# A change to a kernel

A Trainium2 kernel in raw Bass. Each change is traced through the code before it is run; then its result is given, and at the end why.

## The inputs

From the reference program:

~~~python
kernel_name = 'mk_metaformer_d1_conv_nchw256_r2_1e14a9'
~~~

The reference program's inputs, by name, type and shape:

~~~text
x: float32 [32, 128, 56, 56]
L0_conv_w: float32 [128, 128, 3, 3]
L0_conv_b: float32 [128]
L0_conv_gamma: float32 [128]
L0_conv_beta: float32 [128]
L0_ffn_attention_mask: float32 [8, 1, 1, 2048]
L0_ffn_wr: float32 [128, 1]
L0_ffn_br: float32 [1]
L0_ffn_w1: float32 [128, 512]
L0_ffn_b1: float32 [512]
L0_ffn_w2: float32 [512, 128]
L0_ffn_b2: float32 [128]
~~~

## The kernel

This version passes the check below. Parts that the changes do not touch are left out, as marked.

~~~python
import numpy as np
import concourse.bass as bass
from concourse import mybir
from contextlib import ExitStack
C = 128
SIDE = 56
TOK = SIDE * SIDE
ROWS = 8
T = ROWS * SIDE
NCH = TOK // T
TAPS = 9
PAD = SIDE + 2
TILE = 112
NT = TOK // TILE
TPG = T // TILE
HID = 512
# ... lines 17 to 22 stand in the diff
SUB = C // CAND
SLEN = TOK // SUB
ROUNDS = 8
MR_ROWS, MR_COLS = 98, 32
EPS = 1e-5
# ... lines 28 to 35 stand in the diff
    t[:, K_ID:K_ID + C] = p == q
    t[:, K_CEN:K_CEN + C] = (p == q) - 1.0 / C
    t[:, K_CAND:K_CAND + CAND - 1] = p % CAND == q[:, 1:CAND]
    t[:, K_STRI:K_STRI + C] = p < q
# ... lines 40 to 46 stand in the diff
TRANSPOSE_AT = [1, 3, 4, 5, 9, 10, 11]
VAR_AT = 11
STAT_AT = 23
NORM_AT = [31, 39, 51, 54, 63, 72, 74]
# ... lines 51 to 54 left out
SCAN_AT = 68
OUT_AT = [25, 28, 31, 34, 38, 44, 49]
GATE_OUT_AT = 17
ROWS_AT = 24
# ... lines 59 to 72 stand in the diff
            return ctx.enter_context(nc.sbuf_tensor(name, shape, dt))
        def sem(name):
# ... lines 75 to 83 stand in the diff
        w2_c = sb("w2_c", [C, NB, C], f32)
        b1c = sb("b1c", [C, NB], f32)
        cols = sb("cols", [C, 8], f32)
        cb_c, gamma_c, beta_c, b2_c, wr_c, br_c = (cols[:, i:i + 1] for i in range(6))
        wsel_h = sb("wsel_h", [C, 2 * COLS], f16)
        wsel_l = sb("wsel_l", [C, 2 * COLS], f16)
        wr_s = sb("wr_s", [C, 1], f32)
        norms = sb("norms", [C, 2], f32)
        roots = sb("roots", [C, 2], f32)
        up = sb("up", [C, 2], f32)
        undo = sb("undo", [C, 2], f32)
        sm = sb("sm", [C, 32], f32)
        (bound, abs_sum, bn_ve, bn_r, mean_y, bias_d) = (sm[:, i:i + 1] for i in range(6))
        half = sm[:, 6:8]
# ... lines 98 to 103 stand in the diff
        neg_b = sb("neg_b", [C, 1], f32)
        cand0 = sb("cand0", [C, 1], f32)
        alpha = sb("alpha", [C, 1], f32)
# ... lines 107 to 129 stand in the diff
        rm = sb("rm", [TILE, 2, NT], f32)
# ... lines 131 to 141 stand in the diff
        cnt_c = sb("cnt_c", [C, 1], f16)
        cand_sel = sb("cand_sel", [C, CAND - 1], f16)
# ... lines 144 to 156 stand in the diff
        squares_ready = sem("squares_ready")
        squares_summed = sem("squares_summed")
        bound_ready = sem("bound_ready")
        bound_rooted = sem("bound_rooted")
        cw_centred = sem("cw_centred")
        abs_summed = sem("abs_summed")
        cw_signed = sem("cw_signed")
        cw_transposed = sem("cw_transposed")
        tables_ready = sem("tables_ready")
        var_bn_ready = sem("var_bn_ready")
# ... lines 167 to 181 stand in the diff
        x1_ready = sem("x1_ready")
        transposed = sem("transposed")
        stats_taken = sem("stats_taken")
        stat_step = sem("stat_step")
# ... lines 186 to 213 left out
        gate_in = [sem(f"gate_in{part}") for part in range(2)]
# ... lines 215 to 221 left out
        def wait_count(eng, semaphore, value):
            if not (isinstance(value, int) and value <= 0):
                eng.wait_ge(semaphore, value)
        def pairs(eng, body, first, last, lo, hi):
            for n in range(lo, first):
                body(n, n % 2)
            turns = (last - first) // 2
            with eng.Fori(0, turns) as k:
                body(k * 2 + first, first % 2)
# ... lines 231 to 236 stand in the diff
            return not is_int(n) or low <= n < high
        def cut(t, c, size=T):
            return t[:, c * size:(c + 1) * size]
        LOW_PART_AT = [p + 1 for p in NORM_AT]
        def due(table, shift, n, b, pos):
            steps = [table] if is_int(table) else table
# ... lines 243 to 247 left out
        def done(table, shift, n, pos):
            steps = [table] if is_int(table) else table
            if is_int(n):
                return sum((m - shift) * POS + p < n * POS + pos for m in range(n_img) for p in steps)
# ... lines 252 to 266 stand in the diff
                sp.dma_start(cols[:, i:i + 1], p.rearrange("(c a) -> c a", a=1)).then_inc(params_in, 16)
            sp.dma_start(wr_c, wr_in).then_inc(params_in, 16)
            sp.dma_start(br_c, br_in.rearrange("(a n) -> a n", a=1).to_broadcast([C, 1])).then_inc(params_in, 16)
# ... lines 270 to 294 stand in the diff
                sp.dma_start(out_v[bass.ds(n * C, C), PART[part]], yo[b][:, PART[part]]).then_inc(out_saved[b], 16)
            def phase2(n, b):
                if has(n + 2, 2):
                    sp.wait_ge(base_ready, n * NCH + HALF)
                    load_x(n + 2, b, 0)
                    load_y(n + 2, b, 0)
                if has(n - 1):
                    sp.wait_ge(gate_ready, n)
                    sp.dma_start(g_dram[bass.ds(n - 1, 1), :].rearrange("a (r t) -> (a r) t", t=MR_COLS),
                                 mk[:, 5, :]).then_inc(gate_saved, 16)
                if has(n + 1):
                    sp.wait_ge(rms_ready, n + 2)
# ... lines 307 to 309 left out
                if has(n):
                    sp.wait_ge(w_taken, n + 1)
                    for part in range(2):
                        count = min(NQ, NCH - part * NQ)
                        sp.dma_start(w_dram[bass.ds(n, 1), part * NQ * T:(part * NQ + count) * T]
                                     .rearrange("a (c t) -> (a c) t", t=T),
                                     wrow[part:part + (count - 1) * COLS + 1:COLS, :]).then_inc(w_saved, 16)
                    sp.wait_ge(w_saved, (n + 1) * 32)
# ... lines 318 to 320 left out
                    sp.dma_start(wk[:, :], w_n.rearrange("a (r t) -> (a r) t", t=MR_COLS)).then_inc(w_mask_in, 16)
                if has(n + 2, 2):
                    sp.wait_ge(base_ready, (n + 1) * NCH)
                    load_x(n + 2, b, 1)
                    load_y(n + 2, b, 1)
                if has(n - 1):
                    store(n - 1, 1 - b, 0)
                    store(n - 1, 1 - b, 1)
            pairs(sp, phase2, *P2, -2, n_img + 1)
            for b in range(2):
                sp.wait_ge(out_saved[b], 32 * (n_img // 2))
# ... lines 332 to 342 stand in the diff
                pool.wait_ge(relu_ready, n * NCH + c + 1)
                nc.gpsimd.tensor_tensor(cut(xb[b], c), cut(xb[b], c), zr[(b + c) % 2][:, :],
                                        ALU.add).then_inc(x1_ready, 1)
            def low_part(n, b, c):
                pool.wait_ge(th_ready, n * NCH + c + 1)
                nc.gpsimd.tensor_tensor(cut(tl, c), tr[(b + c) % 2][:, :], cut(th, c),
                                        ALU.subtract).then_inc(tl_ready, 1)
            def add_base(m, b, c):
# ... lines 351 to 353 left out
                nc.gpsimd.tensor_tensor(cut(yo[b], c), cut(yo[b], c), cut(base[b], c),
                                        ALU.add).then_inc(out_ready, 1)
            def phase2(n, b):
# ... lines 357 to 363 stand in the diff
                    for m, mb, c in due(LOW_PART_AT, 1, n, b, pos):
                        if has(m - 1):
                            pool.wait_ge(h_done, ((m - 1) * NCH + c + 1) * NB)
                            pool.wait_ge(w_done, m)
                        low_part(m, mb, c)
                    for m, mb, c in due([p + 1 for p in OUT_AT], -1, n, b, pos):
                        add_base(m, mb, c)
            pairs(pool, phase2, *P2, -2, n_img + 1)
# ... lines 372 to 410 stand in the diff
                    slot, j = divmod(pos, 2 * NB)
                    if j < NB and has(n):
                        g = n * NCH + slot
# ... lines 414 to 416 left out
                        nc.scalar.activation(hs[(b + slot) % 2][:, j, :], ps[:, H_BANK + j, 0:T],
                                             ACT.Gelu_apprx_tanh, bias=b1c[:, j:j + 1],
                                             scale=undo[:, 1:2]).then_inc(h_ready, 1)
# ... lines 420 to 432 left out
                    for m, mb, _ in due(GATE_OUT_AT, -1, n, b, pos):
# ... lines 434 to 436 left out
                        for part in range(2):
                            act.dma_start(gate_all[:, PART[part]], g_dram[bass.ds(m, 1), PART[part]]
                                          .to_broadcast([C, (HALF, NCH - HALF)[part] * T])).then_inc(gate_in[part], 16)
                    for m, mb, c in due(RELU_AT, 2, n, b, pos):
                        if c in (0, HALF):
                            act.wait_ge(xy_in[mb][c // HALF], (m - mb) * 16 + 32)
                        wait_count(act, x1_ready, m * NCH + c - 1)
                        nc.scalar.activation(zr[(mb + c) % 2][:, :], cut(y16[mb], c), ACT.Relu,
                                             bias=bn_t[:, :], scale=bn_s[:, :]).then_inc(relu_ready, 1)
                    for m, mb, c in due(LOW_PART_AT, 1, n, b, pos):
# ... lines 447 to 450 left out
                        nc.scalar.activation(cut(th, c), tr[(mb + c) % 2][:, :], ACT.Copy).then_inc(th_ready, 1)
            pairs(act, phase2, *P2, -2, n_img + 1)
        @block.vector
        def _(dve):
            done = [0]
            def link(ins):
                done[0] += 1
                ins.then_inc(prep, 1)
                dve.wait_ge(prep, done[0])
# ... lines 460 to 479 stand in the diff
            cw3 = cw.rearrange("o (i t) -> o i t", t=TAPS)
            cwc3 = cwc.rearrange("o (i t) -> o i t", t=TAPS)
            for t in range(TAPS):
# ... lines 483 to 505 stand in the diff
            V.memset(half, 0.5)
# ... lines 507 to 517 stand in the diff
            link(V.tensor_scalar(undo[:, :], undo[:, :], 1.0 / W_TOP, None, ALU.mult))
            link(V.reciprocal(up[:, :], undo[:, :]))
            V.tensor_scalar(undo[:, :], undo[:, :], 1.0 / T_SCALE, None, ALU.mult)
            V.tensor_scalar(w1_s[:, :], w1_f, up[:, 1:2], None, ALU.mult)
            link(V.tensor_scalar(wr_s[:, :], wr_c, up[:, 0:1], None, ALU.mult))
# ... lines 523 to 527 left out
            link(V.scalar_tensor_tensor(lo_c, br_c, -1.0, br_c, ALU.mult, ALU.max))
            link(V.tensor_tensor(bound, roots[:, 0:1], lo_c, ALU.add))
            link(V.tensor_scalar(bound.bitcast(i32), bound.bitcast(i32), 0x7F800000, None, ALU.bitwise_and))
            link(V.tensor_scalar(neg_b[:, :], bound, -2.0, None, ALU.mult))
            for r in range(ROUNDS):
                last = V.tensor_scalar(steps[:, r:r + 1], neg_b[:, :], -2.0 / CAND ** (r + 1), None, ALU.mult)
# ... lines 534 to 543 stand in the diff
            link(V.tensor_scalar(bn_ve, bn_mv[:, 1:2], alpha[:, :], alpha[:, :], ALU.mult, ALU.mult))
            V.tensor_scalar(bn_ve, bn_ve, EPS, None, ALU.add).then_inc(var_bn_ready, 1)
            link(V.tensor_tensor(bias_d, cb_c, mean_y, ALU.subtract))
            dve.wait_ge(bn_rooted, 1)
            link(V.tensor_tensor(bn_r, bn_r, gamma_c, ALU.mult))
            V.tensor_tensor(bn_s[:, :], bn_r, alpha[:, :], ALU.mult).then_inc(coef_ready, 1)
            V.scalar_tensor_tensor(bn_t[:, :], bias_d, bn_r, beta_c, ALU.mult, ALU.add).then_inc(coef_ready, 1)
            def tile_stats(m, c):
                dve.wait_ge(transposed, m * NCH + c + 1)
                for i in range(TPG):
                    last = V.bn_stats(st[:, c * TPG + i, :], ps[0:TILE, BC0 + c % 2, i * C:(i + 1) * C])
                last.then_inc(stats_taken, 1)
# ... lines 556 to 560 left out
            def token_variance(m):
# ... lines 562 to 567 left out
                V.tensor_scalar(ve_c, var_c, 1.0 / C / T_SCALE ** 2, EPS / T_SCALE ** 2, ALU.mult,
                                ALU.add).then_inc(var_ready, 1)
            def mean_over_std(m):
                dve.wait_ge(rstd_ready, m + 1)
                V.scalar_tensor_tensor(rm[:, 1, :], mean2, 0.5, rm[:, 0, :], ALU.mult, ALU.mult).then_inc(mr_ready, 1)
            def split_stats(m):
# ... lines 574 to 578 left out
                V.tensor_tensor(rms[:, 2, :, :], rrest[:, :, :], rms[:, 1, :, :], ALU.subtract).then_inc(rms_ready, 1)
            def scale_tokens(m, b, c):
# ... lines 581 to 583 left out
                V.tensor_tensor(ur[ring][:, :], cut(xb[b], c), ps[:, BC0, 0:T], ALU.mult).then_inc(u_ready, 1)
            def centre_tokens(m, b, c):
# ... lines 586 to 591 left out
                V.tensor_tensor(tr[ring][:, :], ur[ring][:, :], ps[:, BC1, 0:T], ALU.subtract).then_inc(t_ready, 1)
            def token_base(m, b, c):
# ... lines 594 to 598 left out
                V.scalar_tensor_tensor(cut(base[b], c), tr[ring][:, :], 1.0 / T_SCALE, cut(xb[b], c), ALU.mult,
                                       ALU.add).then_inc(base_ready, 1)
            def take_router(n):
# ... lines 602 to 604 left out
                V.tensor_scalar(wrow[:, :], ps[:, T_BANK, 0:T], undo[:, 0:1], br_c,
                                ALU.mult, ALU.add).then_inc(w_taken, 1)
            SEARCH_STEPS = 3 * ROUNDS - 1
            def count_above(n, r):
# ... lines 609 to 612 left out
                with nc.allow_low_precision(reason="integers up to SLEN"):
                    V.tensor_scalar(junk[:, :], wse[:, :], cand0[:, :] if r == 0 else cand_c, None, ALU.is_ge,
                                    ALU.add, accum_out=cnt_c[:, :]).then_inc(part_counts, 1)
            def choose(n, r):
                dve.wait_ge(counts_summed, n * ROUNDS + r + 1)
                V.tensor_scalar(reached[:, :], cnt_ps, float(TOP), None, ALU.is_ge, ALU.add,
                                accum_out=idx_c).then_inc(search_step, 1)
            def raise_end(n, r):
                dve.wait_ge(search_step, n * SEARCH_STEPS + 3 * r + 1)
                V.tensor_scalar(lo_c, idx_c, steps[:, r:r + 1], neg_b[:, :] if r == 0 else lo_c,
                                ALU.mult, ALU.add).then_inc(search_step, 1)
            def next_candidate(n, r):
                dve.wait_ge(search_step, n * SEARCH_STEPS + 3 * r + 2)
                if r + 1 < ROUNDS:
                    V.tensor_scalar(cand_c, lo_c, candc[:, r + 1:r + 2], None, ALU.add).then_inc(search_step, 1)
# ... lines 628 to 632 left out
            def find_ties(n):
# ... lines 634 to 639 left out
                V.tensor_reduce(rowe_c[R, :], ties, AX.X, ALU.add).then_inc(ties_ready, 1)
# ... lines 641 to 644 left out
            def gates(n):
# ... lines 646 to 653 left out
                V.tensor_tensor(gate, chosen, wk[:, :], ALU.mult).then_inc(gate_ready, 1)
            def apply_gate(m, b, c):
                g = m * NCH + c
                dve.wait_ge(gate_in[c // HALF], (m + 1) * 16)
                dve.wait_ge(y_taken, g + 1)
                V.tensor_tensor(cut(yo[b], c), cut(yo[b], c), cut(gate_all, c), ALU.mult).then_inc(gated, 1)
# ... lines 660 to 697 left out
                            find_ties(m)
            for n in range(-1, n_img + 1):
                phase2(n, n % 2)
# ... lines 701 to 742 stand in the diff
                wait_count(pe, t_ready if c % 2 else u_ready, done(NORM_AT, 1, n, pos))
                if c > 1:
                    pe.wait_ge(stats_taken, m * NCH + c - 1)
                for i in range(TPG):
                    lo = c * T + i * TILE
                    last = nc.tensor.transpose(ps[0:TILE, BC0 + c % 2, i * C:(i + 1) * C], xb[b][:, lo:lo + TILE], ident)
                last.then_inc(transposed, 1)
            def router(n, b, part):
# ... lines 751 to 754 left out
                for i, (w, t) in enumerate(((wsel_h, th), (wsel_h, tl), (wsel_l, th))):
                    for q, c in enumerate(chunks):
                        last = M(ps[q * COLS:(q + 1) * COLS, T_BANK, 0:T], w[:, COLS - part:2 * COLS - part], cut(t, c),
                                 start=part == 0 and i == 0, stop=c + NQ >= NCH and i == 2)
                if part == 1:
                    last.then_inc(w_done, 1)
            def rows_of_stats(m, n, pos):
                pe.wait_ge(mr_ready, m + 1)
                wait_count(pe, u_ready, done(NORM_AT, 1, n, pos))
                for q in range(2):
                    last = nc.tensor.transpose(ps[0:NT, BC0, q * C:q * C + TILE], rm[:, q, :],
                                               ident[0:TILE, 0:TILE])
                last.then_inc(stat_rows, 1)
            def spread_stats(m, b, c, n, pos):
# ... lines 769 to 772 left out
                wait_count(pe, stats_taken, done(TRANSPOSE_AT, 1, n, pos + 1))
                wait_count(pe, rms_ready, done(STAT_AT, 1, n, pos + 1))
                M(ps[:, BC0, 0:T], ones_b[0:PIECES, :], cut(rows[0:PIECES, :], c), start=True, stop=True).then_inc(bc_stats, 1)
                wait_count(pe, t_ready, g)
                M(ps[:, BC1, 0:T], ones_b[32:32 + PIECES, :], cut(rows[32:32 + PIECES, :], c), start=True, stop=True).then_inc(bc_stats, 1)
            def hidden(n, b, c, j):
# ... lines 779 to 782 left out
                bank = ps[:, H_BANK + j, 0:T]
# ... lines 784 to 786 left out
                M(bank, w1_l[:, blk], cut(th, c), start=False, stop=True).then_inc(h_done, 1)
            def output(n, b, c, j):
# ... lines 789 to 791 left out
                first, final = j == 0, j == NB - 1
                bank = ps[:, Y_BANK, 0:T]
                pe.wait_ge(h_ready, g * NB + j + 1)
                last = M(bank, w2_c[:, j, :], hs[(b + c) % 2][:, j, :], start=first, stop=final)
                if j == NB - 1:
                    last.then_inc(y_done, 1)
# ... lines 798 to 803 left out
            def transpose_ties(n):
# ... lines 805 to 808 left out
                M(off_ps, kt[R, K_STRI:K_STRI + MR_ROWS], rowe_c[R, :], start=False, stop=True).then_inc(ties_t, 1)
# ... lines 810 to 856 left out
~~~

## The check

Each version is built for the chip and then run in the instruction-level simulator with its race detector on. The run must end, and the outputs must be finite and agree with the reference within bounds. A version can fail by a data race, a semaphore race, a deadlock, NaN or inf, wrong values, a read of memory that it has not written, or a refusal by the build. The simulator fills memory that was never written with NaN and refuses most reads of bytes that still belong to an earlier tile.

## Change 1, to the kernel above

~~~diff
--- before.py
+++ after.py
@@ -17,6 +17,10 @@
 NB = HID // C
 TOP = max(1, int(0.5 * TOK)) - 1
 HALF = (NCH + 1) // 2
+PACK = 3072.0
+MEAN_FROM = 2
+MEAN_SLOT = 2
+V_RING = 3
 CAND = 16
 COLS = 32
 NQ = C // COLS
@@ -28,8 +32,8 @@
 PIECES = 3
 T_SCALE = 1024.0
 W_TOP = 2.0 ** 14
-K_ID, K_CEN, K_STRI, K_TRIU, K_ONES, K_CAND, K_CIDX, K_MHALF, K_END = (
-    0, 128, 256, 384, 416, 544, 560, 561, 561 + NT)
+K_ID, K_CEN, K_STRI, K_TRIU, K_ONES, K_CAND, K_CIDX, K_MHALF, K_MSEL, K_END = (
+    0, 128, 256, 384, 416, 544, 560, 561, 561 + NT, 561 + NT + 2 * COLS)
 def constants():
     t = np.zeros((C, K_END), np.float32)
     p, q = np.arange(C)[:, None], np.arange(C)[None, :]
@@ -40,7 +44,8 @@
     t[:, K_TRIU:K_TRIU + MR_COLS] = p <= q[:, :MR_COLS]
     t[:, K_ONES:K_ONES + C] = 1.0
     t[:, K_CIDX] = np.arange(C) % CAND
-    t[:, K_MHALF:K_END] = -0.5
+    t[:, K_MHALF:K_MSEL] = -0.5
+    t[:, K_MSEL + COLS] = 1.0 / C
     return t
 POS = 2 * NB * NCH
 RELU_AT = [9, 10, 21, 29, 34, 42, 50]
@@ -59,14 +64,16 @@
 def block_kernel(nc, consts, x_in, cw_in, cb_in, gamma_in, beta_in, wr_in, br_in, w1_in, b1_in,
                  w2_in, b2_in, out, n_img):
     f32, f32r = mybir.dt.float32, mybir.dt.float32r
-    bf16, f16, i32 = mybir.dt.bfloat16, mybir.dt.float16, mybir.dt.int32
+    bf16, f16, i32, i16 = mybir.dt.bfloat16, mybir.dt.float16, mybir.dt.int32, mybir.dt.int16
+    NP = n_img // 2
     ALU = mybir.AluOpType
     ACT = mybir.ActivationFunctionType
     AX = mybir.AxisListType
     x_v = x_in.rearrange("b c h w -> (b c) (h w)")
     out_v = out.rearrange("b c h w -> (b c) (h w)")
-    y_dram = nc.dram_tensor("y_int", [n_img * C, TOK], f16).ap()
+    y_dram = [nc.dram_tensor(f"y_int{b}", [NP * C, TOK], (f16, i16)[b]).ap() for b in range(2)]
     g_dram = nc.dram_tensor("gate_row", [n_img, TOK], f32).ap()
+    m_dram = nc.dram_tensor("mean_row", [n_img, TOK], f32).ap()
     w_dram = nc.dram_tensor("w_row", [n_img, TOK], f32).ap()
     with ExitStack() as ctx:
         def sb(name, shape, dt):
@@ -75,9 +82,8 @@
             return ctx.enter_context(nc.semaphore(name))
         kt = sb("kt", [C, K_END], f32)
         ident = kt[:, K_ID:K_ID + C]
-        centre_r = sb("centre_r", [C, C], f32r)
         ones_b = sb("ones_b", [C, C], bf16)
-        cwT = sb("cwT", [C, TAPS, C], bf16)
+        cwT = sb("cwT", [C, TAPS, C], f32r)
         w1_h = sb("w1_h", [C, HID], f16)
         w1_l = sb("w1_l", [C, HID], f16)
         w1_s = sb("w1_s", [C, HID], f32)
@@ -98,6 +104,8 @@
         squares = sm[:, 8:10]
         wmean = sm[:, 16:16 + TAPS]
         bn_mv = sm[:, 26:28]
+        bn_early, bn_late, bn_apart = sm[:, 10:12], sm[:, 12:14], sm[:, 14:15]
+        EARLY = n_img - 2
         ident_b = sb("ident_b", [C, C], bf16)
         steps = sb("steps", [C, ROUNDS], f32)
         candc = sb("candc", [C, ROUNDS], f32)
@@ -107,23 +115,23 @@
         bn_s = sb("bn_s", [C, 1], f32)
         bn_t = sb("bn_t", [C, 1], f32)
         xb = [sb(f"xb{b}", [C, TOK], f32) for b in range(2)]
-        y16 = [sb(f"y16{b}", [C, TOK], f16) for b in range(2)]
+        y16 = [sb("y16a", [C, TOK], f16), sb("y16b", [C, TOK], i16)]
         base = [sb(f"base{b}", [C, TOK], f32) for b in range(2)]
         yo = [sb(f"yo{b}", [C, TOK], f32) for b in range(2)]
         th = sb("th", [C, TOK], f16)
         tl = sb("tl", [C, TOK], f16)
-        sg = [yo[b][:, 0:PAD * PAD // 2].bitcast(bf16).rearrange("p (r w) -> p r w", w=PAD) for b in range(2)]
-        bnst = base[0][:, 0:n_img * NCH * 6].rearrange("p (g s) -> p g s", s=6)
-        xh = [sb(f"xh{b}", [C, T], f32r) for b in range(2)]
-        xl = [sb(f"xl{b}", [C, T], f32r) for b in range(2)]
+        packs = [sb(f"packs{b}", [C, PAD * PAD], f32r) for b in range(2)]
+        pk = [t[:, :].rearrange("p (r w) -> p r w", w=PAD) for t in packs]
+        sgn = [[sb(f"sgn{b}{k}", [C, T], bf16) for k in range(2)] for b in range(2)]
         zr = [sb(f"zr{b}", [C, T], f32) for b in range(2)]
         ur = [sb(f"ur{b}", [C, T], f32) for b in range(2)]
         tr = [sb(f"tr{b}", [C, T], f32) for b in range(2)]
         hs = [sb(f"hs{b}", [C, NB, T], f32) for b in range(2)]
         cw, cwc = (o[:, TOK - C * TAPS:TOK] for o in yo)
-        cwa = base[1][:, 0:C * TAPS]
-        cws = base[1][:, C * TAPS:C * TAPS * 3 // 2].bitcast(bf16).rearrange("o (t i) -> o t i", i=C)
-        w1_f = base[1][:, 2 * C * TAPS:2 * C * TAPS + HID]
+        cwa = th[:, 0:2 * C * TAPS].bitcast(f32)
+        cws = tl[:, 0:C * TAPS].bitcast(bf16).rearrange("o (t i) -> o t i", i=C)
+        w1_f = tl[:, C * TAPS:C * TAPS + 2 * HID].bitcast(f32)
+        xs = [xb[0], xb[1], base[0], base[1]]
         rows = sb("rows", [C, TOK], bf16)
         st = sb("st", [TILE, NT, 6], f32)
         stw = sb("stw", [TILE, 6, NT], f32)
@@ -131,11 +139,13 @@
         rms = sb("rms", [NT, PIECES, 2, TILE], bf16)
         rrest = sb("rrest", [NT, 2, TILE], f32)
         wrow = sb("wrow", [C, T], f32)
+        mrow = ur
         wse = sb("wse", [C, SLEN], f32)
         junk = sb("junk", [C, SLEN], bf16)
         wk = sb("wk", [MR_ROWS, MR_COLS], f32)
         mk = sb("mk", [MR_ROWS, 8, MR_COLS], f32)
         gate_all = sb("gate_all", [C, TOK], f32)
+        bnst = gate_all[:, 0:n_img * NCH * 6].rearrange("p (g s) -> p g s", s=6)
         et = sb("et", [MR_COLS, MR_ROWS], f32)
         srch = sb("srch", [C, 8], f32)
         lo_c, cand_c, rowg_c, rowe_c, off_c, idx_c = (srch[:, i:i + 1] for i in range(6))
@@ -144,13 +154,12 @@
         reached = sb("reached", [C, CAND - 1], f32)
         ps = ctx.enter_context(nc.psum_tensor("ps", [C, 8, 512], f32))
         H_BANK, Y_BANK, T_BANK, BC0, BC1 = 0, 4, 5, 6, 7
-        CEN_BANK, CONV_BANK = 0, 2
+        V_BANK, CEN_BANK, MEAN_BANK = 0, 3, 6
         ties_sb = mk[:, 2, :]
         cnt_ps = ps[:, T_BANK, 0:CAND - 1]
         off_ps = ps[0:MR_ROWS, T_BANK, T:T + 1]
         cw_loaded = sem("cw_loaded")
         kt_loaded = sem("kt_loaded")
-        x0_begun = sem("x0_begun")
         params_in = sem("params_in")
         prep = sem("prep")
         prep_pool = sem("prep_pool")
@@ -167,15 +176,22 @@
         bn_rooted = sem("bn_rooted")
         cw_ready = sem("cw_ready")
         border_clear = sem("border_clear")
-        x_in_s = [sem(f"x_in{b}") for b in range(2)]
-        xh_ready = sem("xh_ready")
-        split_ready = sem("split_ready")
+        x_in_s = [[sem(f"x_in{b}_{part}") for part in range(2)] for b in range(2)]
+        packed = sem("packed")
+        scaled = sem("scaled")
+        high_taken = sem("high_taken")
+        decoded = sem("decoded")
+        mean_done = sem("mean_done")
+        mean_copied = sem("mean_copied")
+        mean_saved = sem("mean_saved")
+        mean_in = [sem(f"mean_in{b}") for b in range(4)]
+        levelled = sem("levelled")
+        levelled_last = sem("levelled_last")
         centred = sem("centred")
         signed = sem("signed")
         conv_done = sem("conv_done")
-        y_copied = sem("y_copied")
         bn_taken = sem("bn_taken")
-        y_saved = [sem(f"y_saved{b}") for b in range(2)]
+        y_saved = [sem(f"y_saved{part}") for part in range(2)]
         coef_ready = sem("coef_ready")
         xy_in = [[sem(f"xy_in{b}_{part}") for part in range(2)] for b in range(2)]
         relu_ready = sem("relu_ready")
@@ -231,6 +247,32 @@
                 body(k * 2 + (first + 1), (first + 1) % 2)
             for n in range(first + 2 * turns, hi):
                 body(n, n % 2)
+        def signs_upto(q, c, k):
+            return q * 2 * NCH + 2 * c + 2 - k
+        def by_mean(q, c):
+            return q >= MEAN_FROM and c < HALF
+        def centres_upto(q, c, k):
+            if q < MEAN_FROM:
+                return signs_upto(q, c, k)
+            return MEAN_FROM * 2 * NCH + (q - MEAN_FROM) * 2 * (NCH - HALF) + 2 * (c - HALF) + 2 - k
+        def centred_before(q, c):
+            if c > (HALF if q >= MEAN_FROM else 0):
+                return q, c - 1
+            return q - 1, NCH - 1
+        FIRST_CENTRES = ([(0, 4)], [(0, 5)], [(0, 6)], [(1, 0)], [(1, 1), (1, 2)], [(1, 3), (1, 4)], [(1, 5), (1, 6)])
+        FIRST_SIGNS = ([(0, 2), (0, 3)], [(0, 4)], [(0, 5)], [(0, 6)], [(1, 0)], [(1, 1), (1, 2)], [(1, 3), (1, 4)])
+        def centres_at(p, c):
+            if p == 0:
+                return FIRST_CENTRES[c]
+            return [(p + 1, c)] if p + 1 < NP and not by_mean(p + 1, c) else []
+        def signs_at(p, c):
+            if p == 0:
+                return FIRST_SIGNS[c]
+            if c == 0:
+                return [(1, 5), (1, 6)] if p == 1 else [(p, NCH - 1)]
+            return [(p + 1, c - 1)] if p + 1 < NP else []
+        def mean_cut(n, c):
+            return cut(yo[n % 2], c) if n % 4 > 1 else hs[n % 2][:, c, :]
         def is_int(n):
             return isinstance(n, int)
         def has(n, low=0, high=n_img):
@@ -252,15 +294,17 @@
             return (n + shift) * len(steps) + (sum(p < pos for p in steps) - sum(p - POS >= pos for p in steps))
         MASK_STEPS = 5
         PART = (slice(0, HALF * T), slice(HALF * T, TOK))
-        P1 = (1, n_img - 1)
         P2 = (3, n_img - 3)
         block = ctx.enter_context(nc.Block())
         @block.sync
         def _(sp):
             sp.dma_start(cw, cw_in.rearrange("o i h w -> o (i h w)")).then_inc(cw_loaded, 16)
-            sp.dma_start(xb[0][:, 0:HALF * T], x_v[0:C, 0:HALF * T]).then_inc(x0_begun, 16)
-            sp.dma_start(xb[0][:, HALF * T:TOK], x_v[0:C, HALF * T:TOK]).then_inc(x_in_s[0], 16)
-            sp.dma_start(xb[1][:, :], x_v[C:2 * C, :]).then_inc(x_in_s[1], 16)
+            def load_pair(q, part):
+                for n in (2 * q, 2 * q + 1):
+                    sp.dma_start(xs[n % 4][:, PART[part]], x_v[n * C:(n + 1) * C, PART[part]]
+                                 ).then_inc(x_in_s[q % 2][part], 16)
+            for part in range(2):
+                load_pair(0, part)
             sp.dma_start(w1_f, w1_in).then_inc(params_in, 16)
             sp.dma_start(w2_c[:, :, :], w2_in.rearrange("(n p) d -> p n d", p=C)).then_inc(params_in, 16)
             for i, p in enumerate((cb_in, gamma_in, beta_in, b2_in)):
@@ -270,25 +314,60 @@
             for j in range(NB):
                 sp.dma_start(b1c[:, j:j + 1], b1_in[j * C:(j + 1) * C].rearrange("(c a) -> c a", a=1)
                              ).then_inc(params_in, 16)
+            for part in range(2):
+                load_pair(1, part)
             def load_x(n, b, part):
                 sp.dma_start(xb[b][:, PART[part]], x_v[bass.ds(n * C, C), PART[part]]).then_inc(xy_in[b][part], 16)
             def load_y(n, b, part):
-                sp.dma_start(y16[b][:, PART[part]], y_dram[bass.ds(n * C, C), PART[part]]
+                sp.dma_start(y16[b][:, PART[part]], y_dram[b][bass.ds((n - b) * (C // 2), C), PART[part]]
                              ).then_inc(xy_in[b][part], 16)
-            def phase1(n, b):
-                sp.wait_ge(split_ready, (n + 1) * NCH)
-                if has(n + 2):
-                    sp.dma_start(xb[b][:, :], x_v[bass.ds((n + 2) * C, C), :]).then_inc(x_in_s[b], 16)
+            def save_mean(n):
+                done = n - 2 * MEAN_FROM
+                sp.wait_ge(mean_copied, done + 1)
+                sp.dma_start(m_dram[n:n + 1, 0:HALF * T].rearrange("a (c t) -> (a c) t", t=T),
+                             mrow[n % 2][0:(HALF - 1) * COLS + 1:COLS, :]).then_inc(mean_saved, 16)
+                sp.wait_ge(mean_saved, (done + 1) * 16)
+                if n // 2 >= MEAN_FROM + 2:
+                    sp.wait_ge(levelled, (n // 2 - MEAN_FROM - 1) * 2 * (HALF - 1))
+                    sp.wait_ge(levelled_last, (n // 2 - MEAN_FROM - 1) * 2)
+                if n % 4 > 1:
+                    sp.dma_start(yo[n % 2][:, 0:HALF * T], m_dram[n:n + 1, 0:HALF * T].to_broadcast([C, HALF * T])
+                                 ).then_inc(mean_in[n % 4], 16)
                 else:
-                    for part in range(2):
-                        load_x(n + 2 - n_img, b, part)
-                sp.wait_ge(y_copied, (n + 1) * NCH)
-                sp.dma_start(y_dram[bass.ds(n * C, C), :], y16[b][:, :]).then_inc(y_saved[b], 16)
-            pairs(sp, phase1, 1, n_img - 2, 0, n_img)
-            for b in range(2):
-                sp.wait_ge(y_saved[b], 16 * (n_img // 2))
-                sp.wait_ge(bn_taken, (n_img - 1 + b) * NCH)
-                for part in range(2):
+                    sp.dma_start(hs[n % 2][:, :, :].rearrange("p c t -> p (c t)"), m_dram[n:n + 1, 0:HALF * T]
+                                 .to_broadcast([C, HALF * T])).then_inc(mean_in[n % 4], 16)
+            def store_y(p, part):
+                sp.wait_ge(decoded, p * NCH + (HALF, NCH)[part])
+                for b in range(2):
+                    sp.dma_start(y_dram[b][p * C:(p + 1) * C, PART[part]], y16[b][:, PART[part]]
+                                 ).then_inc(y_saved[part], 16)
+            def phase1(p):
+                if p + 2 <= NP:
+                    sp.wait_ge(signed, (p + 1) * 2 * NCH)
+                    if p + 2 < NP:
+                        load_pair(p + 2, 1)
+                    else:
+                        for b in range(2):
+                            for part in range(2):
+                                load_x(b, b, part)
+                if p:
+                    store_y(p - 1, 1)
+                if MEAN_FROM <= p + 2 < NP:
+                    for n in (2 * p + 4, 2 * p + 5):
+                        save_mean(n)
+                store_y(p, 0)
+                if p + 3 < NP:
+                    sp.wait_ge(signed, (p + 1) * 2 * NCH + 2 * HALF)
+                    load_pair(p + 3, 0)
+            sp.wait_ge(signed, 2 * HALF)
+            load_pair(2, 0)
+            for p in range(NP):
+                phase1(p)
+            store_y(NP - 1, 1)
+            for part in range(2):
+                sp.wait_ge(y_saved[part], 32 * NP)
+                sp.wait_ge(bn_taken, (NP - 1) * 2 * NCH + 2 * (HALF, NCH)[part])
+                for b in range(2):
                     load_y(b, b, part)
             def store(n, b, part):
                 sp.wait_ge(out_ready, n * NCH + (HALF, NCH)[part])
@@ -332,11 +411,36 @@
         @block.gpsimd
         def _(pool):
             for b in range(2):
-                nc.gpsimd.memset(sg[b], 0.0).then_inc(border_clear, 1)
+                nc.gpsimd.memset(packs[b][:, :].bitcast(f32), 0.0).then_inc(border_clear, 1)
             nc.gpsimd.memset(wsel_h[:, :], 0.0).then_inc(prep_pool, 1)
             nc.gpsimd.memset(wsel_l[:, :], 0.0).then_inc(prep_pool, 1)
-            pool.wait_ge(bound_ready, 1)
-            nc.gpsimd.tensor_tensor(roots[:, :], norms[:, :], half, ALU.pow).then_inc(bound_rooted, 1)
+            def level(n, c):
+                q = n // 2
+                if c == 0:
+                    pool.wait_ge(mean_in[n % 4], 16 * ((q - MEAN_FROM) // 2 + 1))
+                x_c = cut(xs[n % 4], c)
+                nc.gpsimd.tensor_tensor(x_c, x_c, mean_cut(n, c), ALU.subtract).then_inc(levelled, 1)
+            def pack(q, c):
+                if c == 0:
+                    pool.wait_ge(border_clear, 2)
+                    if q > 1:
+                        pool.wait_ge(conv_done, (q - 1) * NCH)
+                pool.wait_ge(signed, signs_upto(q, c, 0))
+                pool.wait_ge(scaled, q * NCH + c + 1)
+                first, second = (sgn[k][(q * NCH + c) % 2][:, :].rearrange("p (r w) -> p r w", w=SIDE) for k in range(2))
+                nc.gpsimd.tensor_tensor(pk[q % 2][:, 1 + c * ROWS:1 + (c + 1) * ROWS, 1:1 + SIDE], second, first,
+                                        ALU.add).then_inc(packed, 1)
+            for q in range(NP):
+                for c in range(NCH):
+                    if q >= MEAN_FROM and c < HALF - 1:
+                        for k in (1, 0):
+                            level(2 * q + k, c)
+                    if c:
+                        pack(q, c - 1)
+                pack(q, NCH - 1)
+                if q == 2:
+                    pool.wait_ge(bound_ready, 1)
+                    nc.gpsimd.tensor_tensor(roots[:, :], norms[:, :], half, ALU.pow).then_inc(bound_rooted, 1)
             pool.wait_ge(var_bn_ready, 1)
             nc.gpsimd.tensor_tensor(bn_r, bn_ve, kt[:, K_MHALF:K_MHALF + 1], ALU.pow).then_inc(bn_rooted, 1)
             def residual(n, b, c):
@@ -357,7 +461,7 @@
                 for pos in range(POS):
                     for m, mb, _ in due(VAR_AT + 1, 1, n, b, pos):
                         pool.wait_ge(var_ready, m + 1)
-                        nc.gpsimd.tensor_tensor(rm[:, 0, :], stw[:, 5, :], kt[0:TILE, K_MHALF:K_END],
+                        nc.gpsimd.tensor_tensor(rm[:, 0, :], stw[:, 5, :], kt[0:TILE, K_MHALF:K_MSEL],
                                                 ALU.pow).then_inc(rstd_ready, 1)
                     for m, mb, c in due(RELU_AT, 2, n, b, pos):
                         residual(m, mb, c)
@@ -372,39 +476,48 @@
         @block.scalar
         def _(act):
             act.dma_start(kt[:, :], consts).then_inc(kt_loaded, 16)
+            def sign(q, c):
+                for k in (1, 0):
+                    n = 2 * q + k
+                    if by_mean(q, c):
+                        if c < HALF - 1:
+                            act.wait_ge(levelled, (q - MEAN_FROM) * 2 * (HALF - 1) + 2 * c + 2 - k)
+                        else:
+                            act.wait_ge(levelled_last, (q - MEAN_FROM) * 2 + 2 - k)
+                        z = cut(xs[n % 4], c)
+                    else:
+                        act.wait_ge(centred, centres_upto(q, c, k))
+                        z = ps[:, CEN_BANK + k, 0:T]
+                    chunk = q * NCH + c
+                    wait_count(act, packed, chunk - 1)
+                    nc.scalar.activation(sgn[k][chunk % 2][:, :], z, ACT.Sign).then_inc(signed, 1)
+                act.wait_ge(signed, signs_upto(q, c, 1))
+                nc.scalar.activation(sgn[1][chunk % 2][:, :], sgn[1][chunk % 2][:, :], ACT.Copy,
+                                     scale=PACK).then_inc(scaled, 1)
+            for c in range(2):
+                sign(0, c)
             act.wait_ge(cw_centred, 1)
-            nc.scalar.activation(cwa, cwc, ACT.Abs, accum_out=abs_sum).then_inc(abs_summed, 1)
             nc.scalar.activation(cws, cwc.rearrange("o (i t) -> o t i", t=TAPS),
                                  ACT.Sign).then_inc(cw_signed, 1)
             for t in range(TAPS):
                 act.wait_ge(cw_transposed, t + 1)
-                nc.scalar.activation(cwT[:, t, :], ps[:, t % 2, 0:C // 2].bitcast(bf16),
+                nc.scalar.activation(cwT[:, t, :], ps[:, V_BANK + t % 2, 0:C // 2].bitcast(bf16),
                                      ACT.Copy).then_inc(cw_ready, 1)
-            def sign(n, b, c):
-                g = n * NCH + c
-                act.wait_ge(centred, g + 1)
-                if c == 0:
-                    if has(n - 2):
-                        act.wait_ge(conv_done, (n - 1) * NCH)
-                    if is_int(n) and n < 2:
-                        act.wait_ge(border_clear, n + 1)
-                bank = CEN_BANK + (b + c) % 2
-                nc.scalar.activation(sg[b][:, 1 + c * ROWS:1 + (c + 1) * ROWS, 1:1 + SIDE],
-                                     ps[:, bank, 0:T].rearrange("p (r w) -> p r w", w=SIDE),
-                                     ACT.Sign).then_inc(signed, 1)
-            for c in range(NCH):
-                sign(0, 0, c)
-            def phase1(n, b):
+            def take_high(p, c):
+                chunk = p * NCH + c
+                act.wait_ge(conv_done, chunk + 1)
+                if p:
+                    act.wait_ge(y_saved[c // HALF], p * 32)
+                    act.wait_ge(bn_taken, (p - 1) * 2 * NCH + 2 * c + 2)
+                nc.scalar.activation(cut(y16[1], c), ps[:, V_BANK + chunk % V_RING, 0:T], ACT.Copy,
+                                     scale=1.0 / PACK).then_inc(high_taken, 1)
+            for p in range(NP):
                 for c in range(NCH):
-                    act.wait_ge(conv_done, n * NCH + c + 1)
-                    if c == 0 and has(n - 2):
-                        act.wait_ge(y_saved[b], (n - b) * 8)
-                        act.wait_ge(bn_taken, (n - 1) * NCH)
-                    nc.scalar.activation(cut(y16[b], c), ps[:, CONV_BANK + (b + c) % 2, 0:T],
-                                         ACT.Copy).then_inc(y_copied, 1)
-                    if has(n + 1):
-                        sign(n + 1, 1 - b, c)
-            pairs(act, phase1, 3, n_img - 1, 0, n_img)
+                    for q, d in signs_at(p, c):
+                        sign(q, d)
+                    take_high(p, c)
+                if p == 0:
+                    nc.scalar.activation(cwa, cwc, ACT.Abs, accum_out=abs_sum).then_inc(abs_summed, 1)
             act.wait_ge(coef_ready, 2)
             def phase2(n, b):
                 for pos in range(POS):
@@ -460,20 +573,6 @@
             V = nc.vector
             dve.wait_ge(kt_loaded, 16)
             V.tensor_copy(ident_b[:, :], ident).then_inc(tables_ready, 1)
-            V.tensor_copy(centre_r[:, :], kt[:, K_CEN:K_CEN + C]).then_inc(tables_ready, 1)
-            def split(n, b, c):
-                g = n * NCH + c
-                if is_int(n) and n == 0:
-                    if c in (0, HALF):
-                        dve.wait_ge(x_in_s[0] if c else x0_begun, 16)
-                elif c == 0:
-                    dve.wait_ge(x_in_s[b], (n - b) * 8 + 16)
-                wait_count(dve, centred, g - 1)
-                V.tensor_copy(xh[(b + c) % 2][:, :], cut(xb[b], c)).then_inc(xh_ready, 1)
-            def split_low(n, b, c):
-                dve.wait_ge(xh_ready, n * NCH + c + 1)
-                V.tensor_tensor(xl[(b + c) % 2][:, :], cut(xb[b], c), xh[(b + c) % 2][:, :].bitcast(f32),
-                                ALU.subtract).then_inc(split_ready, 1)
             dve.wait_ge(cw_loaded, 16)
             link(V.tensor_reduce(wmean, cw.rearrange("o (i t) -> o t i", t=TAPS), AX.X, ALU.add))
             link(V.tensor_scalar(wmean, wmean, 1.0 / C, None, ALU.mult))
@@ -483,23 +582,47 @@
                 last = V.tensor_scalar(cwc3[:, :, t], cw3[:, :, t], wmean[:, t:t + 1], -1.0, ALU.subtract, ALU.max)
             link(last)
             V.tensor_scalar(cwc, cwc, 1.0, None, ALU.min).then_inc(cw_centred, 1)
-            for c in range(NCH):
-                split(0, 0, c)
-                split_low(0, 0, c)
-            def batch_stats(n, b, c):
-                g = n * NCH + c
-                dve.wait_ge(y_copied, g + 1)
-                V.bn_stats(bnst[:, bass.ds(g, 1), :], cut(y16[b], c)).then_inc(bn_taken, 1)
-            def phase1(n, b):
+            def batch_stats(p, c):
+                for k in range(2):
+                    g = (2 * p + k) * NCH + c
+                    dve.wait_ge(high_taken if k else decoded, p * NCH + c + 1)
+                    V.bn_stats(bnst[:, g:g + 1, :], cut(y16[k], c)).then_inc(bn_taken, 1)
+            def copy_mean(n):
+                done = n - 2 * MEAN_FROM
+                dve.wait_ge(mean_done, done + 1)
+                if done > 1:
+                    dve.wait_ge(mean_saved, (done - 1) * 16)
+                V.tensor_copy(mrow[n % 2][:, :], ps[:, MEAN_BANK + n % 2, 0:T]).then_inc(mean_copied, 1)
+            def level_last(n):
+                q = n // 2
+                dve.wait_ge(mean_in[n % 4], 16 * ((q - MEAN_FROM) // 2 + 1))
+                x_c = cut(xs[n % 4], HALF - 1)
+                V.tensor_tensor(x_c, x_c, mean_cut(n, HALF - 1), ALU.subtract).then_inc(levelled_last, 1)
+            def decode(p, c):
+                chunk = p * NCH + c
+                dve.wait_ge(high_taken, chunk + 1)
+                if p:
+                    dve.wait_ge(y_saved[c // HALF], p * 32)
+                    dve.wait_ge(bn_taken, (p - 1) * 2 * NCH + 2 * c + 1)
+                V.scalar_tensor_tensor(cut(y16[0], c), cut(y16[1], c), -PACK, ps[:, V_BANK + chunk % V_RING, 0:T],
+                                       ALU.mult, ALU.add).then_inc(decoded, 1)
+            def phase1(p):
                 for c in range(NCH):
-                    if has(n + 1):
-                        split(n + 1, 1 - b, c)
-                        split_low(n + 1, 1 - b, c)
+                    if p and c == MEAN_SLOT + 1 and MEAN_FROM <= p + 2 < NP:
+                        for k in range(2):
+                            copy_mean(2 * p + 4 + k)
+                    if c == HALF - 1 and MEAN_FROM <= p + 1 < NP:
+                        for k in (1, 0):
+                            level_last(2 * p + 2 + k)
                     if c:
-                        batch_stats(n, b, c - 1)
-                    elif has(n - 1):
-                        batch_stats(n - 1, 1 - b, NCH - 1)
-            phase1(0, 0)
+                        batch_stats(p, c - 1)
+                    elif 0 < p < NP - 1:
+                        batch_stats(p - 1, NCH - 1)
+                    decode(p, c)
+                if p == 0:
+                    for k in range(2):
+                        copy_mean(4 + k)
+            phase1(0)
             dve.wait_ge(params_in, 16 * N_PARAMS)
             V.tensor_copy(cand_sel[:, :], kt[:, K_CAND:K_CAND + CAND - 1])
             V.tensor_copy(ones_b[:, :], kt[:, K_ONES:K_ONES + C])
@@ -507,11 +630,11 @@
             V.tensor_tensor(squares[:, 0:1], wr_c, wr_c, ALU.mult)
             link(V.tensor_tensor(w1_s[:, :], w1_f, w1_f, ALU.mult))
             V.tensor_reduce(squares[:, 1:2], w1_s[:, :], AX.X, ALU.add).then_inc(squares_ready, 1)
-            phase1(1, 1)
+            phase1(1)
             dve.wait_ge(squares_summed, 1)
-            link(V.tensor_scalar(norms[:, :], ps[:, BC0, 0:2], float(C), 1e-30, ALU.mult, ALU.add))
+            link(V.tensor_scalar(norms[:, :], ps[:, T_BANK, 0:2], float(C), 1e-30, ALU.mult, ALU.add))
             V.tensor_scalar(norms[:, 1:2], norms[:, 1:2], 1.0 / C, None, ALU.mult).then_inc(bound_ready, 1)
-            phase1(2, 0)
+            phase1(2)
             dve.wait_ge(bound_rooted, 1)
             link(V.tensor_scalar(undo[:, :].bitcast(i32), roots[:, :].bitcast(i32), 0x7F800000, None,
                                  ALU.bitwise_and))
@@ -534,10 +657,22 @@
             link(last)
             link(V.tensor_scalar(candc[:, :], steps[:, :], kt[:, K_CIDX:K_CIDX + 1], None, ALU.mult))
             link(V.tensor_tensor(cand0[:, :], neg_b[:, :], candc[:, 0:1], ALU.add))
-            pairs(dve, phase1, 3, n_img - 1, 3, n_img)
-            batch_stats(n_img - 1, (n_img - 1) % 2, NCH - 1)
+            for p in range(3, NP - 1):
+                phase1(p)
+            batch_stats(NP - 2, NCH - 1)
+            dve.wait_ge(bn_taken, EARLY * NCH)
+            V.bn_aggr(bn_early, bnst[:, 0:EARLY * NCH, :])
+            phase1(NP - 1)
+            batch_stats(NP - 1, NCH - 1)
             dve.wait_ge(bn_taken, n_img * NCH)
-            link(V.bn_aggr(bn_mv, bnst[:, :, :]))
+            link(V.bn_aggr(bn_late, bnst[:, EARLY * NCH:n_img * NCH, :]))
+            share = EARLY / n_img
+            link(V.tensor_tensor(bn_apart, bn_early[:, 0:1], bn_late[:, 0:1], ALU.subtract))
+            V.scalar_tensor_tensor(bn_mv[:, 0:1], bn_apart, share, bn_late[:, 0:1], ALU.mult, ALU.add)
+            link(V.scalar_tensor_tensor(bn_apart, bn_apart, share, bn_apart, ALU.mult, ALU.mult))
+            V.tensor_scalar(bn_early[:, 1:2], bn_early[:, 1:2], share, None, ALU.mult)
+            link(V.tensor_tensor(bn_late[:, 1:2], bn_late[:, 1:2], bn_apart, ALU.add))
+            link(V.scalar_tensor_tensor(bn_mv[:, 1:2], bn_late[:, 1:2], 1.0 - share, bn_early[:, 1:2], ALU.mult, ALU.add))
             dve.wait_ge(abs_summed, 1)
             link(V.tensor_scalar(alpha[:, :], abs_sum, 1.0 / (C * TAPS), None, ALU.mult))
             link(V.scalar_tensor_tensor(mean_y, bn_mv[:, 0:1], alpha[:, :], cb_c, ALU.mult, ALU.add))
@@ -701,42 +836,59 @@
         @block.tensor
         def _(pe):
             M = nc.tensor.matmul
-            pe.wait_ge(tables_ready, 2)
+            def centre(q, c):
+                for k in (1, 0):
+                    if k and (c == 0 or c == HALF):
+                        pe.wait_ge(x_in_s[q % 2][c // HALF], 32 * (q // 2 + 1))
+                    before = centred_before(q, c)
+                    if before[0] >= 0:
+                        pe.wait_ge(signed, signs_upto(*before, k))
+                    M(ps[:, CEN_BANK + k, 0:T], kt[:, K_CEN:K_CEN + C], cut(xs[(2 * q + k) % 4], c),
+                      start=True, stop=True).then_inc(centred, 1)
+            def token_means(q):
+                pe.wait_ge(x_in_s[q % 2][0], 32 * (q // 2 + 1))
+                for k in range(2):
+                    done = 2 * q + k - 2 * MEAN_FROM
+                    if done > 1:
+                        pe.wait_ge(mean_copied, done - 1)
+                    for c in range(HALF):
+                        last = M(ps[c * COLS:(c + 1) * COLS, MEAN_BANK + k, 0:T],
+                                 kt[:, K_MSEL + COLS:K_MSEL + 2 * COLS], cut(xs[(2 * q + k) % 4], c),
+                                 start=True, stop=True)
+                    last.then_inc(mean_done, 1)
+            def conv(p, c):
+                chunk = p * NCH + c
+                pe.wait_ge(packed, p * NCH + min(c + 2, NCH))
+                wait_count(pe, decoded, chunk - V_RING + 1)
+                bank = ps[:, V_BANK + chunk % V_RING, 0:T].rearrange("p (r w) -> p r w", w=SIDE)
+                for t in range(TAPS):
+                    dy, dx = divmod(t, 3)
+                    last = M(bank, cwT[:, t, :], pk[p % 2][:, c * ROWS + dy:c * ROWS + dy + ROWS, dx:dx + SIDE],
+                             start=t == 0, stop=t == TAPS - 1)
+                last.then_inc(conv_done, 1)
+            pe.wait_ge(kt_loaded, 16)
+            for c in range(2):
+                centre(0, c)
+            pe.wait_ge(tables_ready, 1)
             pe.wait_ge(cw_signed, 1)
             for t in range(TAPS):
                 wait_count(pe, cw_ready, t - 1)
-                nc.tensor.transpose(ps[:, t % 2, 0:C // 2].bitcast(bf16), cws[:, t, :],
+                nc.tensor.transpose(ps[:, V_BANK + t % 2, 0:C // 2].bitcast(bf16), cws[:, t, :],
                                     ident_b[:, :]).then_inc(cw_transposed, 1)
             pe.wait_ge(cw_ready, TAPS)
-            def centre(n, b, c):
-                g = n * NCH + c
-                pe.wait_ge(split_ready, g + 1)
-                wait_count(pe, signed, g - 1)
-                bank = ps[:, CEN_BANK + (b + c) % 2, 0:T]
-                M(bank, centre_r[:, :], xh[(b + c) % 2][:, :], start=True, stop=False)
-                M(bank, centre_r[:, :], xl[(b + c) % 2][:, :], start=False, stop=True).then_inc(centred, 1)
-            def conv(n, b, c):
-                g = n * NCH + c
-                pe.wait_ge(signed, n * NCH + min(c + 2, NCH))
-                wait_count(pe, y_copied, g - 1)
-                bank = ps[:, CONV_BANK + (b + c) % 2, 0:T].rearrange("p (r w) -> p r w", w=SIDE)
-                for t in range(TAPS):
-                    dy, dx = divmod(t, 3)
-                    last = M(bank, cwT[:, t, :], sg[b][:, c * ROWS + dy:c * ROWS + dy + ROWS, dx:dx + SIDE],
-                             start=t == 0, stop=t == TAPS - 1)
-                last.then_inc(conv_done, 1)
-            for c in range(NCH):
-                centre(0, 0, c)
-            def phase1(n, b):
+            for c in range(2, 4):
+                centre(0, c)
+            for p in range(NP):
                 for c in range(NCH):
-                    conv(n, b, c)
-                    if has(n + 1):
-                        centre(n + 1, 1 - b, c)
-            phase1(0, 0)
-            pe.wait_ge(squares_ready, 1)
-            M(ps[:, BC0, 0:2], kt[:, K_ONES:K_ONES + C], squares, start=True, stop=True).then_inc(squares_summed, 1)
-            pairs(pe, phase1, *P1, 1, n_img)
-            pe.wait_ge(y_copied, n_img * NCH)
+                    conv(p, c)
+                    for q, d in centres_at(p, c):
+                        centre(q, d)
+                    if c == (MEAN_SLOT if p else NCH - 1) and MEAN_FROM <= p + 2 < NP:
+                        token_means(p + 2)
+                if p == 0:
+                    pe.wait_ge(squares_ready, 1)
+                    M(ps[:, T_BANK, 0:2], kt[:, K_ONES:K_ONES + C], squares, start=True, stop=True).then_inc(squares_summed, 1)
+            pe.wait_ge(decoded, NP * NCH)
             pe.wait_ge(bn_taken, n_img * NCH)
             def transposes(m, b, c, n, pos):
                 pe.wait_ge(x1_ready, m * NCH + c + 1)
~~~

### Trace

1. Hunks in order.
   - Constants: PACK, MEAN_FROM, V_RING and the K_MSEL columns.
   - DRAM: `y_dram` becomes one f16 and one i16 tensor; `m_dram` is new.
   - SBUF: `cwT` becomes f32r. `packs`/`pk` and `sgn` replace `sg`, `xh`, `xl`. `cwa`, `cws`, `w1_f` move into `th`/`tl`. `xs` aliases `xb` and `base`, `mrow` aliases `ur`, and `bnst` moves to `gate_all`.
   - PSUM: V banks 0-2, centre banks 3-4, squares bank 5, mean banks 6-7.
   - New semaphores and schedule helpers.
   - SP, Pool, ACT, DVE and PE phase 1 are rewritten by image pairs. The batch norm aggregate is split.

2. Space. `packs` adds 2 x 13456 B, `sgn` 3584, `cwT` 2304 and `kt` 256. Removed are 7168 B for `xh`/`xl` and 512 for `centre_r`. The printed tensors sum to about 199,000 B per partition against about 208 KiB usable, a margin above 5 KiB.

3. Constants. K_MSEL = 589, and the 1/C column is 621. `token_means` takes columns 621:653, which is K_END. Output lands on partitions 0, 32, 64, 96 for c = 0..3, each start=True in its own quadrant. `0:(HALF - 1) * COLS + 1:COLS` reads exactly those rows.

4. Are the aliases disjoint? `cw` and `cwc` lie in `yo` columns 1984..3135, and the mean broadcast fills 0..1791. `cwa` is `th` 0..2303 (1152 floats). `cws` is `tl` 0..1151 and `w1_f` is 1152..2175 (512 floats). `hs` holds four chunks of 448, equal to HALF. In `sm`, 10:12, 12:14 and 14 miss squares 8:10 and wmean 16:25. Disjoint. `th` is rewritten by ACT only after `coef_ready`, which follows `abs_summed`.

5. Packing arithmetic. `sgn[1]` becomes ±3072, exact in bf16, and the sum ±3072±1 needs 12 significant bits. The conv total is below 1152 x 3073, about 3.54M, under 2^24. The low part over PACK is at most 0.375, so rounding to nearest gives the odd image's integer in i16. `-PACK * high + ps` then restores the even image, at most 1152, exact in f16. This rests on a rounding int16 conversion and on f32r keeping 12 bits; the Trainium skill states neither.

6. PSUM ring. conv chunk g writes bank g%3 and waits `decoded` >= g-2, so chunk g-3 is decoded. `decode` waits `high_taken`, so ACT and DVE do not share a bank at once. The cw transposes use banks 0 and 1 and `cw_ready` reaches 9 before conv 0. A centre on bank 3+k waits the previous centre's sign of that k. (2,4) waits signs_upto(1,6,k), and (2,5) waits (2,4). No collision.

7. x loads. load_pair(2,0) waits signed 8, so chunks 0..3 of pair 0 are signed. load_pair(2,1) waits 14; load_pair(3,0) waits 22 = 14+8. Last: p = NP-2 loads `xb` for phase 2 after signed (NP-1)*14, and pair NP-2 sits in `xb` if NP is even. x is [32, 128, 56, 56], so n_img = 32 and NP = 16 is even. The x_in_s counts 32, 64 can be met only by the intended pairs, since a reload follows the signs that waited on the earlier count.

8. First trips for deadlock.
   - PE issues centre (0,0),(0,1), the transposes, then (0,2),(0,3). centre(0,3) needs sign(0,2), which ACT issues before take_high(0,0).
   - At c=4 PE needs signed (1,1) for centre(1,2). ACT gives it at c=5 after take_high(0,4), whose conv is already issued.
   - At c=6 centre(1,6) needs sign(1,5), which is ACT's first work at p=1, behind take_high(0,6) and Abs. Both can complete.
   - token_means(2) needs x_in_s[0][0] >= 64, sent after signed 8. DVE copies 4 and 5 at the end of phase1(0), and SP saves them, then stores y(0,0). take_high(1,0) waits y_saved[0] >= 32, which that store gives.

9. Middle trip p=1.
   - sign(2,0) needs levelled 1 then 2. Pool does image 5 then 4 after pack(1,6), whose sign came at ACT c=0.
   - DVE at c=3 needs mean_done 3, from PE after conv(1,2) and load_pair(3,0) (signed 22, reached in p=0).
   - level_last then runs before decode(1,3), and sign(2,3) comes after take_high(1,3).
   - load_pair(4,0) waits signed 36, reached at ACT (1,4).
   - take_high(1,4) waits y_saved[1] >= 32; SP reaches store_y(0,1) after signed 28, given at ACT c=0.

   The order is acyclic, and p=2 repeats it shifted.

10. Pack buffers. pack(q,0) waits conv_done (q-1)*7, so pair q-2 has left packs[q%2]. Sign of chunk g waits packed g-1, so chunk g-2 is packed and the `sgn` slot is free. The in-place scale waits the k=1 sign, and pack waits both `scaled` and `signed`. Borders are zeroed first under border_clear 2. conv c waits packed c+2, covering the row below.

11. Mean buffers. Images 8, 9 reuse `hs` after levelled 6 and levelled_last 2; images 10, 11 reuse `yo` after 12 and 4. copy_mean(6) waits mean_saved 16, so mrow[0] has been read. SP waits each save before the next, so the count is unambiguous. `ur` in phase 2 follows level_last, which waited a broadcast issued after the save.

12. y path. y_saved reaches 32 per pair, and pair p is not stored until decoded p, so the count p*32 has one meaning. y16[1] reuse also waits bn_taken (p-1)*14+2c+2. The stats of (p-1,6) run before decode(p,0) on DVE, with an explicit call before p = NP-1. The load row (n-b)*64 equals p*128.

13. Aggregate. `bn_early` lacks its own increment. Is its later read ordered? DVE is strict FIFO, and later increments of bn_taken are waited at n_img*NCH, so the wait follows its completion. The variance share*ve + (1-share)*(vl + share*d^2) is right, as is the mean. The last `link` covers the unlinked `bn_mv` mean write.

14. Legality. Pool touches only SBUF, and DVE reads one PSUM tensor in `decode`. The f32 `memset` into f32r storage, `bn_stats` on i16 and f32r moving data at odd columns are the builder risks; nothing printed forbids them. Phase 2 starts after decoded and bn_taken are full, which frees banks 0-7.

15. Forecast: pass. The riskiest access is ACT's overwrite of y16[1] for the next pair, closed by the y_saved and bn_taken waits. What remains open is int16 rounding and f32r handling.

Verdict before the run: it passes the check (chance of passing: 77 in 100).

### Result

The version passed the check.

## Why change 1 passed

A near version produced NaN or inf:

~~~text
NonfiniteError: y16b has 111665 nan elements, 48.682076590401785%
~~~

From that version to this one:

~~~diff
--- before.py
+++ after.py
@@ -72,5 +72,5 @@
     x_v = x_in.rearrange("b c h w -> (b c) (h w)")
     out_v = out.rearrange("b c h w -> (b c) (h w)")
-    y_dram = nc.dram_tensor("y_int", [n_img * C, TOK], f16).ap()
+    y_dram = [nc.dram_tensor(f"y_int{b}", [NP * C, TOK], (f16, i16)[b]).ap() for b in range(2)]
     g_dram = nc.dram_tensor("gate_row", [n_img, TOK], f32).ap()
     m_dram = nc.dram_tensor("mean_row", [n_img, TOK], f32).ap()
@@ -320,5 +320,5 @@
                 sp.dma_start(xb[b][:, PART[part]], x_v[bass.ds(n * C, C), PART[part]]).then_inc(xy_in[b][part], 16)
             def load_y(n, b, part):
-                sp.dma_start(y16[b][:, PART[part]].bitcast(f16), y_dram[bass.ds(n * C, C), PART[part]]
+                sp.dma_start(y16[b][:, PART[part]], y_dram[b][bass.ds((n - b) * (C // 2), C), PART[part]]
                              ).then_inc(xy_in[b][part], 16)
             def save_mean(n):
@@ -339,6 +339,6 @@
             def store_y(p, part):
                 sp.wait_ge(decoded, p * NCH + (HALF, NCH)[part])
-                for n in (2 * p, 2 * p + 1):
-                    sp.dma_start(y_dram[n * C:(n + 1) * C, PART[part]], y16[n % 2][:, PART[part]].bitcast(f16)
+                for b in range(2):
+                    sp.dma_start(y_dram[b][p * C:(p + 1) * C, PART[part]], y16[b][:, PART[part]]
                                  ).then_inc(y_saved[part], 16)
             def phase1(p):
~~~

`take_high` writes the odd image's conv sum into `y16[1]`, declared `i16`, and that integer takes a round trip through DRAM. A small negative integer is a NaN pattern when viewed as `f16`: -1 to -1023 are 0xFFFF down to 0xFC01. An int16 tensor shows no NaN while it keeps its type.

The near version had one `f16` `y_dram` and moved the tile with `.bitcast(f16)` in `store_y` and `load_y`. Its message says y16b has 111665 NaN elements, 48.68 %. That ratio gives 229376 elements, which is 128 x 1792, one `PART[0]`. About half of a centred sum being negative fits. The message names no instruction; the first DMA out of `y16[1]` for part 0 is the likely one.

This version gives each parity its own tensor, `(f16, i16)[b]`. It stores with `y_dram[b][p * C:(p + 1) * C, PART[part]], y16[b][:, PART[part]]`, so both sides are int16. `load_y` reads row (n-b)*64, which is p*128, matching the store.

The NaN rule comes from the message and the f16 format. Harm on a chip from the near version is not shown (not run).

The trace in hindsight. The forecast was right. The counts behind it hold: `signed` 14, 22 and 36, `y_saved` 32 per pair, `levelled` 6 and 12, and about 199,000 B of SBUF. Step 12 settled the order and the row index of the y path, but no step asked what a DMA makes of int16 bytes under an f16 view. The dtype change of `y_dram` is only listed in step 1, so the near version's fault was not weighed.

Step 5 rested on a guess about int16 rounding and float32r precision, step 7 on an even NP. The pass settles these for the check, as it does the builder's acceptance of step 14's operands. It does not settle rounding on the chip.

To carry over. When a change stores integers in a tile that used to hold floats, follow each DMA of it and check that both sides carry the integer dtype, because small negative int16 values read as f16 are NaN to the simulator's check.
